# Moving both layer-norm apply steps of the attention phase from the vector engine to the pool engine, with related reordering on the pool, scalar and vector queues

A Trainium2 kernel in raw Bass, reviewed for correctness before it was run.

## The reference

~~~python
import numpy as np
import jax
import jax.numpy as jnp
def _softmax(x, axis=-1):
    return jax.nn.softmax(x, axis=axis)
def _gelu(x):
    return jax.nn.gelu(x, approximate=True)
def _silu(x):
    return jax.nn.silu(x)
def _sigmoid(x):
    return jax.nn.sigmoid(x)
def _layernorm(x, axis=-1, eps=1e-05):
    m = jnp.mean(x, axis=axis, keepdims=True)
    v = jnp.var(x, axis=axis, keepdims=True)
    return (x - m) / jnp.sqrt(v + eps)
def _scatter_add(tgt, idx, src, axis=0):
    return tgt.at[idx].add(src)
def _segment_sum(src, seg, n):
    return jax.ops.segment_sum(src, seg, n)
kernel_name = 'mk_xattn_ffn_d1_seqx_r2_36c7b2'
def setup_inputs(seed: int=0):
    np.random.seed(seed)
    _w = jnp.asarray
    def _rec_inputs():
        import jax
        import jax.numpy as jnp
        _rk = jax.random.key(seed)
        x = -0.0002928 + 1 * jax.random.normal(jax.random.fold_in(_rk, 1), (32, 100, 512), jnp.float32)
        _lenS = 100 - jax.random.randint(jax.random.fold_in(_rk, 7), (32,), 0, max(1, 100 // 4) + 1, jnp.int32)
        _lenS2 = 722 - jax.random.randint(jax.random.fold_in(_rk, 8), (32,), 0, max(1, 722 // 4) + 1, jnp.int32)
        _ctx_1024P = jax.random.normal(jax.random.fold_in(_rk, 11), (32, 16, 512), jnp.float32)
        _ctx_1024c = jax.random.dirichlet(jax.random.fold_in(_rk, 511), 0.3 * jnp.ones((16,), jnp.float32), (32, 722))
        _ctx_1024t = jnp.einsum('bsk,bkd->bsd', _ctx_1024c, _ctx_1024P)
        _ctx_1024t = _ctx_1024t * jax.lax.rsqrt(jnp.mean(jnp.square(_ctx_1024t)) + 1e-12) * 0.953939
        ctx_1024 = -1.39393e-06 + 0.999914 * (_ctx_1024t + 0.3 * jax.random.normal(jax.random.fold_in(_rk, 611), (32, 722, 512), jnp.float32))
        return (x, ctx_1024)
    x, ctx_1024 = _rec_inputs()
    def _L0_xattn_setup():
        import jax, jax.numpy as jnp
        import numpy as np
        D_MODEL = 512
        NHEAD = 16
        D_K = D_MODEL // NHEAD
        key = jax.random.key(seed)
        ks = jax.random.split(key, 8)
        B, S = (2, 1024)
        scale = 1.0 / np.sqrt(D_MODEL)
        return {'Q': jax.random.normal(ks[0], (B, S, D_MODEL), dtype=jnp.float32), 'K': jax.random.normal(ks[1], (B, S, D_MODEL), dtype=jnp.float32), 'V': jax.random.normal(ks[2], (B, S, D_MODEL), dtype=jnp.float32), 'WQ': jax.random.normal(ks[3], (D_MODEL, D_MODEL), dtype=jnp.float32) * scale, 'WK': jax.random.normal(ks[4], (D_MODEL, D_MODEL), dtype=jnp.float32) * scale, 'WV': jax.random.normal(ks[5], (D_MODEL, D_MODEL), dtype=jnp.float32) * scale, 'Wfc': jax.random.normal(ks[6], (D_MODEL, D_MODEL), dtype=jnp.float32) * scale, 'bfc': jax.random.normal(ks[7], (D_MODEL,), dtype=jnp.float32) * 0.01}
    _L0_xattn_all = _L0_xattn_setup()
    _L0_xattn_in = {k: v for k, v in _L0_xattn_all.items() if k in ('WQ', 'WK', 'WV', 'Wfc', 'bfc')}
    del _L0_xattn_all
    def _L0_ffn_setup():
        import jax, jax.numpy as jnp
        import numpy as np
        B, S, D = (4, 2048, 512)
        E, F_EXP = (16, 1024)
        F_C = 2.0
        F_SH = 1024
        key = jax.random.key(seed)
        ks = jax.random.split(key, 8)
        s = 0.02
        return {'hidden_states': jax.random.normal(ks[0], (B, S, D), jnp.float32), 'gate_w': jax.random.normal(ks[1], (E, D), jnp.float32) * s, 'Wg': jax.random.normal(ks[2], (E, F_EXP, D), jnp.float32) * s, 'Wu': jax.random.normal(ks[3], (E, F_EXP, D), jnp.float32) * s, 'Wd': jax.random.normal(ks[4], (E, D, F_EXP), jnp.float32) * s, 'Ws_g': jax.random.normal(ks[5], (F_SH, D), jnp.float32) * s, 'Ws_u': jax.random.normal(ks[6], (F_SH, D), jnp.float32) * s, 'Ws_d': jax.random.normal(ks[7], (D, F_SH), jnp.float32) * s}
    _L0_ffn_all = _L0_ffn_setup()
    _L0_ffn_in = {k: v for k, v in _L0_ffn_all.items() if k in ('gate_w', 'Wg', 'Wu', 'Wd', 'Ws_g', 'Ws_u', 'Ws_d')}
    del _L0_ffn_all
    return {'x': x, 'ctx_1024': ctx_1024, 'L0_xattn_WQ': _L0_xattn_in['WQ'], 'L0_xattn_WK': _L0_xattn_in['WK'], 'L0_xattn_WV': _L0_xattn_in['WV'], 'L0_xattn_Wfc': _L0_xattn_in['Wfc'], 'L0_xattn_bfc': _L0_xattn_in['bfc'], 'L0_ffn_gate_w': _L0_ffn_in['gate_w'], 'L0_ffn_Wg': _L0_ffn_in['Wg'], 'L0_ffn_Wu': _L0_ffn_in['Wu'], 'L0_ffn_Wd': _L0_ffn_in['Wd'], 'L0_ffn_Ws_g': _L0_ffn_in['Ws_g'], 'L0_ffn_Ws_u': _L0_ffn_in['Ws_u'], 'L0_ffn_Ws_d': _L0_ffn_in['Ws_d']}
def reference(x, ctx_1024, L0_xattn_WQ, L0_xattn_WK, L0_xattn_WV, L0_xattn_Wfc, L0_xattn_bfc, L0_ffn_gate_w, L0_ffn_Wg, L0_ffn_Wu, L0_ffn_Wd, L0_ffn_Ws_g, L0_ffn_Ws_u, L0_ffn_Ws_d):
    import jax
    import jax.numpy as jnp
    def _L0_xattn_ref(Q, K, V, WQ, WK, WV, Wfc, bfc):
        import jax, jax.numpy as jnp
        import numpy as np
        D_MODEL = 512
        NHEAD = 16
        D_K = D_MODEL // NHEAD
        B, Sq, _ = Q.shape
        Skv = K.shape[1]
        q = (Q @ WQ.T).reshape(B, Sq, NHEAD, D_K).transpose(0, 2, 1, 3)
        k = (K @ WK.T).reshape(B, Skv, NHEAD, D_K).transpose(0, 2, 1, 3)
        v = (V @ WV.T).reshape(B, Skv, NHEAD, D_K).transpose(0, 2, 1, 3)
        scores = jnp.einsum('bhqd,bhkd->bhqk', q, k) / jnp.sqrt(jnp.float32(D_K))
        causal = jnp.tril(jnp.ones((Sq, Skv), dtype=bool))
        scores = jnp.where(causal, scores, -jnp.inf)
        attn = jax.nn.softmax(scores, axis=-1)
        y = jnp.einsum('bhqk,bhkd->bhqd', attn, v)
        y = y.transpose(0, 2, 1, 3).reshape(B, Sq, D_MODEL)
        return y @ Wfc.T + bfc
    def _L0_ffn_ref(hidden_states, gate_w, Wg, Wu, Wd, Ws_g, Ws_u, Ws_d):
        import jax, jax.numpy as jnp
        import numpy as np
        B, S, D = (4, 2048, 512)
        E, F_EXP = (16, 1024)
        F_C = 2.0
        F_SH = 1024
        b, s, d = hidden_states.shape
        e = gate_w.shape[0]
        cap = int(s * F_C / e)
        logits = jnp.einsum('bsd,ed->bse', hidden_states, gate_w)
        scores = jax.nn.softmax(logits, axis=-1).transpose(0, 2, 1)
        topk_w, topk_idx = jax.lax.top_k(scores, cap)
        x_tok = jnp.take_along_axis(hidden_states[:, None, :, :], topk_idx[..., None], axis=2)
        g = jnp.einsum('becd,efd->becf', x_tok, Wg)
        u = jnp.einsum('becd,efd->becf', x_tok, Wu)
        h = jax.nn.gelu(g, approximate=False) * u
        eo = jnp.einsum('becf,edf->becd', h, Wd) * topk_w[..., None]
        offs = (jnp.arange(b) * s)[:, None, None]
        flat_idx = (topk_idx + offs).reshape(-1)
        flat = jnp.zeros((b * s, d), hidden_states.dtype)
        flat = flat.at[flat_idx].add(eo.reshape(-1, d))
        out = flat.reshape(b, s, d)
        gs = jnp.einsum('bsd,fd->bsf', hidden_states, Ws_g)
        us = jnp.einsum('bsd,fd->bsf', hidden_states, Ws_u)
        shared = jnp.einsum('bsf,df->bsd', jax.nn.gelu(gs, approximate=False) * us, Ws_d)
        return out + shared
    x = x + _L0_xattn_ref(_layernorm(x, axis=-1), ctx_1024, ctx_1024, L0_xattn_WQ, L0_xattn_WK, L0_xattn_WV, L0_xattn_Wfc, L0_xattn_bfc)
    x = x + _L0_ffn_ref(_layernorm(x, axis=-1), L0_ffn_gate_w, L0_ffn_Wg, L0_ffn_Wu, L0_ffn_Wd, L0_ffn_Ws_g, L0_ffn_Ws_u, L0_ffn_Ws_d)
    return x
_drawn_inputs = setup_inputs
def setup_inputs(seed=0):
    import zlib
    import numpy as np
    out = dict(_drawn_inputs(seed))
    spreads = {}
    factors = {'L0_xattn_bfc': 6.631,
     'L0_ffn_gate_w': 5.654,
     'L0_ffn_Wg': 5.364,
     'L0_ffn_Wu': 5.122,
     'L0_ffn_Wd': 5.119,
     'L0_ffn_Ws_g': 6.148,
     'L0_ffn_Ws_u': 5.895,
     'L0_ffn_Ws_d': 5.897}
    for name, (base, spread) in spreads.items():
        noise = np.random.default_rng([zlib.crc32(name.encode()), seed]).standard_normal(out[name].shape)
        drawn = base * np.exp(spread * noise) if base else spread * noise
        out[name] = jnp.asarray(drawn.astype(out[name].dtype))
    for name, factor in factors.items():
        out[name] = (out[name] * factor).astype(out[name].dtype)
    return out
~~~

## The kernel before

This version passed the check below.

Parts that the change does not touch are left out, as marked.

~~~python
from contextlib import ExitStack
import numpy as np
import concourse.bass as bass
from concourse import mybir
P = 128
B, SQ, D = 32, 100, 512
NH = 16
DK = D // NH
KC = D // P
HC = P // DK
TOK = B * SQ
GB = 4
GT = GB * SQ
NG = B // GB
E = 16
F = 1024
FC = F // P
CAP = SQ * 2 // E
SLOTS = B * CAP
XT_N = SLOTS // P
CT = CAP // XT_N
TT = B * E // P
N0 = 512
SH = 1 + (TOK - N0) // SLOTS
EPS = 1e-5
NEG = -1e30
# ... lines 27 to 30 left out
ALU = mybir.AluOpType
ACT = mybir.ActivationFunctionType
AX = mybir.AxisListType
ds = bass.ds
def ge(eng, sem, value):
    if not isinstance(value, int) or value > 0:
        eng.wait_ge(sem, value)
def ge_apart(eng, passed, sem, value):
    ge(eng, sem, value)
    if not isinstance(value, int):
        eng.sem_inc(passed, 1)
class Halves:
    def __init__(self, ctx, nc, name, shape):
        self.hi = ctx.enter_context(nc.sbuf_tensor(name + "_hi", shape, f32r))
        self.lo = ctx.enter_context(nc.sbuf_tensor(name + "_lo", shape, f32r))
# ... lines 46 to 49 left out
def low_part(eng, lo, whole, hi):
    return eng.tensor_tensor(lo, whole, hi.bitcast(f32), ALU.subtract)
def attention(nc, t, logits):
    ctx = ExitStack()
    with ctx:
        def sb(name, shape, dt=f32):
            return ctx.enter_context(nc.sbuf_tensor(name, shape, dt))
        def sem(name):
            return ctx.enter_context(nc.semaphore(name))
        w = {m: Halves(ctx, nc, "w" + m, [P, KC, D]) for m in "kqvo"}
        xin = sb("xin", [SQ, GB, D])
        xn = sb("xn", [SQ, D])
        xT = Halves(ctx, nc, "xT", [P, KC, GT])
        craw = sb("craw", [P, KC, GT])
# ... lines 64 to 71 left out
        xres = sb("xres", [SQ, D])
        x2 = sb("x2", [SQ, 2, D])
        xn2 = sb("xn2", [SQ, D])
        x2T = Halves(ctx, nc, "x2T", [P, KC, GT])
        gate = Halves(ctx, nc, "gate", [P, KC, E])
# ... lines 77 to 83 left out
        stats2 = sb("stats2", [SQ, 2, 6])
        mv1 = sb("mv1", [SQ, 2, 2])
        mv2 = sb("mv2", [SQ, 2, 2])
        half = sb("half", [SQ, 1])
        peak = sb("peak", [SQ, 2, NH])
        total = sb("total", [SQ, 2, NH])
        A = ctx.enter_context(nc.psum_tensor("psA", [P, KC, 512], f32))
        Bk = [ctx.enter_context(nc.psum_tensor(f"psB{i}", [P, 512], f32)) for i in range(2)]
        C = ctx.enter_context(nc.psum_tensor("psC", [P, 512], f32))
        Dk = ctx.enter_context(nc.psum_tensor("psD", [P, 512], f32))
        WS = 2 * len("kqvo")
        WB = 3
# ... lines 96 to 104 left out
        xres_in = sem("xres_in")
        ln1_stats, ln1_mv, ln1_eps, ln1_rstd, xn_done = (sem(s) for s in
            ("ln1_stats", "ln1_mv", "ln1_eps", "ln1_rstd", "xn_done"))
        xt_full, xT_hi, xT_lo = sem("xt_full"), sem("xT_hi_s"), sem("xT_lo_s")
        ctx_hi, ctx_lo = sem("ctx_hi"), sem("ctx_lo")
        B_full, B_act, B_dve = sem("B_full"), sem("B_act"), sem("B_dve")
        kbd_hi, kbd_lo = sem("kbd_hi_s"), sem("kbd_lo_s")
        V_full, v_hi, v_lo = sem("V_full"), sem("v_hi"), sem("v_lo")
        S_full, masked, peaked, shift_done, exped, inverted, normed = (sem(s) for s in
            ("S_full", "masked", "peaked", "shift_done", "exped", "inverted", "normed"))
        PV_full, y_hi, y_lo = sem("PV_full"), sem("y_hi"), sem("y_lo")
        O_full, biased, x2_done = sem("O_full"), sem("biased"), sem("x2_done")
        ln2_stats, ln2_mv, ln2_eps, ln2_rstd, xn2_done = (sem(s) for s in
            ("ln2_stats", "ln2_mv", "ln2_eps", "ln2_rstd", "xn2_done"))
        x2t_full, x2T_hi, x2T_lo = sem("x2t_full"), sem("x2T_hi_s"), sem("x2T_lo_s")
        LG_full, lgT_done, LGt_full, lg_done = (sem(s) for s in
            ("LG_full", "lgT_done", "LGt_full", "lg_done"))
        x2_out = [sem(f"x2_out{i}") for i in range(2)]
        xn2_out = sem("xn2_out")
        x2T_out = sem("x2T_out")
        def stage(j):
# ... lines 126 to 141 left out
        HH = NH // 2
        def groups(eng, step):
# ... lines 144 to 151 left out
            for b in range(3):
                step(NG, b)
        dve_passed, pool_passed, pe_passed = sem("dve_passed"), sem("pool_passed"), sem("pe_passed")
        block = ctx.enter_context(nc.Block())
        @block.sync
        def _(sp):
            def load_x(m, slot):
                sp.dma_start(xin[:, slot, :], t.x[ds(m * SQ, SQ), :]).then_inc(x_in[slot], 16)
            def load_w(j):
                src = t.w["kqvo"[j // 2]].rearrange("(k p) n -> p k n", p=P)
# ... lines 162 to 171 left out
            for j in range(2, WS):
                ge(sp, w_lo, j - WB + 1)
                load_w(j)
                if j == WB:
                    sp.wait_ge(xn_done, 1)
                    load_x(4, 0)
            sp.dma_start(mask[:, :], t.mask).then_inc(consts_in, 16)
# ... lines 179 to 182 left out
            for m in range(5, 8):
                sp.wait_ge(xn_done, m - 3)
                load_x(m, m % GB)
            def step(g, b):
# ... lines 187 to 190 left out
                if has(n + 8) and not (isinstance(g, int) and g >= NG - 2):
                    ge(sp, xn_done, n + 5)
                    load_x(n + 8, b)
                if has(n - 2):
                    sp.wait_ge(x2_done, n - 1)
                    sp.dma_start(t.x2[ds((n - 2) * SQ, SQ), :], x2[:, b % 2, :]).then_inc(x2_out[b % 2], 16)
                    sp.wait_ge(xn2_done, n - 1)
                    sp.dma_start(t.xn2[ds((n - 2) * SQ, SQ), :], xn2[:, :]).then_inc(xn2_out, 16)
                if has(n - 1):
                    ge(sp, x2_done, n - 1)
                    sp.dma_start(xres[:, :], t.x[ds((n - 1) * SQ, SQ), :]).then_inc(xres_in, 16)
                if b == 2 and has(n - 6):
                    sp.wait_ge(x2T_lo, n - 2)
                    for side, dst in ((x2T.hi, t.x2T_hi), (x2T.lo, t.x2T_lo)):
                        sp.dma_start(dst[:, :, ds((g - 1) * GT, GT)], side[:, :, :].bitcast(f32)).then_inc(x2T_out, 16)
            groups(sp, step)
            for i in range(2):
                sp.wait_ge(x2_out[i], 16 * B // 2)
            sp.wait_ge(xn2_out, 16 * B)
            sp.wait_ge(x2T_out, 32 * NG)
        @block.gpsimd
        def _(pool):
            pool.memset(ident[:, :], 0.0).then_inc(setup, 1)
            pool.memset(half[:, :], -0.5).then_inc(setup, 1)
            pool.wait_ge(setup, 2)
            pool.affine_select(out=ident[:, :], in_=ident[:, :], compare_op=ALU.not_equal, fill=1.0,
                               base=0, pattern=[[-1, P]], channel_multiplier=1).then_inc(setup, 1)
            def rstd(mv, slot, stat, eps_done, done, count):
                ge_apart(pool, pool_passed, stat, count)
                var = mv[:, slot, 1:2]
                pool.tensor_scalar(var, var, EPS, None, ALU.add).then_inc(eps_done, 1)
                pool.wait_ge(eps_done, count)
                pool.tensor_tensor(var, var, half[:, :], ALU.pow).then_inc(done, 1)
            def ctx_split(m, b):
                pool.wait_ge(ctx_hi, m + 1)
                s = slice(b * SQ, (b + 1) * SQ)
                low_part(nc.gpsimd, cT.lo[:, :, s], craw[:, :, s], cT.hi[:, :, s]).then_inc(ctx_lo, 1)
            def kbd_split(n, b):
                ge(pool, S_full, n)
                pool.tensor_tensor(kbd.lo[:, :, :].rearrange("p c (j k) -> p c j k", j=HC),
                                   kT.lo[:, :, b * SQ:(b + 1) * SQ].bitcast(f32).unsqueeze(2)
                                   .broadcast_to([P, KC, HC, SQ]),
                                   own[:, :].unsqueeze(1).unsqueeze(3).broadcast_to([P, KC, HC, SQ]),
                                   ALU.mult).then_inc(kbd_lo, 1)
            rstd(mv1, 0, ln1_mv, ln1_eps, ln1_rstd, 1)
            pool.memset(kbd.hi[:, :, :].bitcast(f32), 0.0).then_inc(setup, 1)
            pool.memset(own[:, :], 0.0).then_inc(setup, 1)
            pool.wait_ge(setup, 5)
            pool.affine_select(out=own[:, :], in_=own[:, :], compare_op=ALU.is_ge, fill=1.0, base=-DK,
                               pattern=[[-DK, HC]], channel_multiplier=1).then_inc(setup, 1)
            pool.wait_ge(setup, 6)
            pool.affine_select(out=own[:, :], in_=own[:, :], compare_op=ALU.is_ge, fill=0.0, base=0,
                               pattern=[[-DK, HC]], channel_multiplier=1).then_inc(setup, 1)
            for b in range(GB):
                if b < 2:
                    ctx_split(b, b)
                rstd(mv1, (b + 1) % 2, ln1_mv, ln1_eps, ln1_rstd, b + 2)
            pool.wait_ge(setup, 7)
            pool.wait_ge(B_dve, KC)
            kbd_split(0, 0)
            def normalise(n, b, half):
                heads = slice(half * HH, (half + 1) * HH)
                scores = probs[0:SQ, b % 2, :].rearrange("p (h k) -> p h k", h=NH)[:, heads, :]
                pool.wait_ge(inverted, 2 * n + half + 1)
                pool.tensor_tensor(scores, scores, total[:, b % 2, heads].unsqueeze(2).broadcast_to([SQ, HH, SQ]),
                                   ALU.mult).then_inc(normed, 1)
            def step(g, b):
                n = g * GB + b
                if has(n + 4) and b == 3:
                    ctx_split(n + 4, b)
                if has(n - 2):
                    if isinstance(g, int) and g == 0 and b == 2:
                        pool.wait_ge(consts_in, 32)
                    pool.wait_ge(xres_in, 16 * (n - 1))
                    xr = xres[:, :]
                    pool.tensor_tensor(xr, xr, bias[:, :], ALU.add).then_inc(biased, 1)
                if has(n) and b < GB - 1:
                    kbd_split(n + 1, b + 1)
                if has_next(g, b):
                    pool.wait_ge(B_dve, uses_kq(g, KC - 1))
                    kbd_split(n + 1, 0)
                if has(n):
                    normalise(n, b, 0)
                if has(n - 2):
                    rstd(mv2, b % 2, ln2_mv, ln2_eps, ln2_rstd, n - 1)
                if has(n + 5):
                    rstd(mv1, (b + 1) % 2, ln1_mv, ln1_eps, ln1_rstd, n + 6)
                if has(n + 4) and b < 3:
                    ctx_split(n + 4, b)
                if has(n):
                    normalise(n, b, 1)
            groups(pool, step)
        @block.scalar
        def _(act):
            def copy(out, in_):
                return nc.scalar.activation(out, in_, ACT.Copy)
            def w_split(j):
                act.wait_ge(w_in[j % WB], 16 * (j // WB + 1))
                copy(part(w["kqvo"[j // 2]].hi, j), stage(j)).then_inc(w_hi, 1)
            def xT_split(m, b):
                act.wait_ge(xt_full, m + 1)
                copy(xT.hi[:, :, b * SQ:(b + 1) * SQ], C[:, 0:KC * SQ].rearrange("p (k n) -> p k n", k=KC))\
                    .then_inc(xT_hi, 1)
            def ctx_split(m, b, g):
                if b == 0:
                    act.wait_ge(ctx_in, 16 * (g + 1))
                s = slice(b * SQ, (b + 1) * SQ)
                copy(cT.hi[:, :, s], craw[:, :, s]).then_inc(ctx_hi, 1)
            def kbd_split(n, b):
                for j in range(HC):
                    q = slice(DK * j, DK * (j + 1))
                    last = copy(kbd.hi[q, :, j * SQ:(j + 1) * SQ], kT.hi[q, :, b * SQ:(b + 1) * SQ].bitcast(f32))
                last.then_inc(kbd_hi, 1)
            for b in range(GB):
                ctx_split(b, b, 0)
# ... lines 306 to 319 left out
            for i in range(2 * KC):
                kq_hi(i, i + 1)
                if i == KC - 1:
                    act.wait_ge(B_act, KC)
                    kbd_split(0, 0)
            v_split(0, 0)
            def exponentials(n, b, c):
                if c % 2 == 0:
                    act.wait_ge(shift_done, 2 * n + c // 2 + 1)
                for h in range(c * HC, (c + 1) * HC):
                    scores = probs[0:SQ, b % 2, h * SQ:(h + 1) * SQ]
                    last = nc.scalar.activation(scores, scores, ACT.Exp, bias=peak[:, b % 2, h:h + 1], scale=DK ** -0.5,
                                                accum_out=total[:, b % 2, h:h + 1])
                if c % 2:
                    last.then_inc(exped, 1)
            def p_hi(g, b, c):
                act.wait_ge(B_full, uses_p(g, b, c))
                copy(pT.hi[:, c, :], Bk[c % 2][0:SQ, 0:HC * SQ]).then_inc(B_act, 1)
            def x2T_split(g, b, n):
                act.wait_ge(x2t_full, n - 2)
                o = (b + 1) % GB
                if o == 0 and not (isinstance(g, int) and g == 0):
                    ge(act, x2T_out, 32 * g)
                copy(x2T.hi[:, :, o * SQ:(o + 1) * SQ],
                     C[:, 0:KC * SQ].rearrange("p (k n) -> p k n", k=KC)).then_inc(x2T_hi, 1)
            def logits_turned_in(g):
                act.wait_ge(LG_full, g)
                copy(lgT[:, :], C[0:E, 0:GT]).then_inc(lgT_done, 1)
            def logits_out(g):
                act.wait_ge(LGt_full, g)
                copy(logits[:, ds((g - 1) * GB * E, GB * E)], C[0:SQ, 0:GB * E]).then_inc(lg_done, 1)
            def step(g, b):
                n = g * GB + b
                if has(n + 4) and b == 3:
                    ctx_split(n + 4, b, g + 1)
                if has(n) and b < GB - 1:
                    act.wait_ge(S_full, n + 1)
                    kbd_split(n + 1, b + 1)
                if has(n - 1):
                    ge(act, PV_full, n - 1)
                    for c in (0, 1):
                        p_hi(g, b, c)
                if has(n - 7) and b == 3:
                    logits_turned_in(g)
                if not has_next(g, b) and has(n - 1):
                    for c in (2, 3):
                        p_hi(g, b, c)
                if has(n):
                    exponentials(n, b, 0)
                if has_next(g, b):
                    for i in (0, 1):
                        kq_hi(i, uses_kq(g, i))
                if has(n - 7) and b == 3:
                    logits_out(g)
                if has(n + 4) and b == 3:
                    xT_split(n + 4, b)
                if has_next(g, b):
                    for c in (2, 3):
                        p_hi(g, b, c)
                    exponentials(n, b, 1)
                    for i in (2, 3):
                        kq_hi(i, uses_kq(g, i))
                    act.wait_ge(B_act, uses_kq(g, KC - 1))
                    kbd_split(n + 1, 0)
                if has(n + 4) and b < 3:
                    xT_split(n + 4, b)
                if has(n - 1):
                    act.wait_ge(PV_full, n)
                    ge(act, O_full, n - 1)
                    for j in range(HC):
                        q = slice(DK * j, DK * (j + 1))
# ... lines 391 to 398 left out
                if has(n):
                    exponentials(n, b, 2)
                if has(n + 1):
                    v_split(b + 1, n + 1)
                if has_next(g, b):
                    for i in (6, 7):
                        kq_hi(i, uses_kq(g, i))
                if has(n - 3) and b < 3:
                    x2T_split(g, b, n)
                if has(n + 4) and b < 3:
                    ctx_split(n + 4, b, g + 1)
                if has(n):
                    exponentials(n, b, 3)
                if isinstance(g, int) and g == NG and b == 2:
                    logits_turned_in(g)
                    logits_out(g)
            groups(act, step)
        @block.vector
        def _(dve):
            def w_split(j):
                dve.wait_ge(w_hi, j + 1)
                low_part(nc.vector, part(w["kqvo"[j // 2]].lo, j), stage(j), part(w["kqvo"[j // 2]].hi, j)).then_inc(w_lo, 1)
            def ln1_first(m, slot, g_loads):
                dve.wait_ge(x_in[slot], 16 * g_loads)
                nc.vector.bn_stats(stats1[:, 0, :], xin[:, slot, :]).then_inc(ln1_stats, 1)
                ge(dve, xn_done, m - 1)
                ge_apart(dve, dve_passed, ln1_stats, m + 1)
                nc.vector.bn_aggr(mv1[:, slot % 2, :], stats1[:, 0, :]).then_inc(ln1_mv, 1)
            def ln1_second(m, slot):
                dve.wait_ge(ln1_rstd, m + 1)
                ge(dve, xt_full, m)
                nc.vector.tensor_scalar(xn[:, :], xin[:, slot, :], mv1[:, slot % 2, 0:1],
                                        mv1[:, slot % 2, 1:2], ALU.subtract, ALU.mult).then_inc(xn_done, 1)
            def xT_split(m, b):
                dve.wait_ge(xT_hi, m + 1)
                s = slice(b * SQ, (b + 1) * SQ)
                low_part(nc.vector, xT.lo[:, :, s], C[:, 0:KC * SQ].rearrange("p (k n) -> p k n", k=KC),
                         xT.hi[:, :, s]).then_inc(xT_lo, 1)
            ln1_first(0, 0, 1)
            ln1_second(0, 0)
            for b in (2, 3):
                dve.wait_ge(ctx_hi, b + 1)
                s = slice(b * SQ, (b + 1) * SQ)
                low_part(nc.vector, cT.lo[:, :, s], craw[:, :, s], cT.hi[:, :, s]).then_inc(ctx_lo, 1)
            for b in range(GB):
                w_split(2 * b)
                ln1_first(b + 1, (b + 1) % GB, 1 + (b + 1) // GB)
                w_split(2 * b + 1)
                xT_split(b, b)
                ln1_second(b + 1, (b + 1) % GB)
            dve.wait_ge(gate_hi, 1)
            low_part(nc.vector, gate.lo[:, :, :], gate_raw[:, :, :], gate.hi[:, :, :]).then_inc(gate_lo, 1)
            dve.wait_ge(consts_in, 32)
            def kq_lo(i, use):
                side = kT if i < KC else qT
                dve.wait_ge(B_act, use)
                low_part(nc.vector, side.lo[:, i % KC, :], Bk[i % 2][:, 0:GT], side.hi[:, i % KC, :]).then_inc(B_dve, 1)
            def v_split(b, n):
                dve.wait_ge(v_hi, n + 1)
                low_part(nc.vector, v[b % 2].lo[:, :], Dk[0:SQ, :], v[b % 2].hi[:, :]).then_inc(v_lo, 1)
            for i in range(2 * KC):
                kq_lo(i, i + 1)
            v_split(0, 0)
            def halves(n, b, half):
                heads = slice(half * HH, (half + 1) * HH)
                scores = probs[0:SQ, b % 2, :].rearrange("p (h k) -> p h k", h=NH)[:, heads, :]
                return scores, peak[:, b % 2, heads]
            def masks(g, n, b, half):
                scores, _ = halves(n, b, half)
                chunks = slice(half * KC // 2, (half + 1) * KC // 2)
                if half == 0:
                    dve.wait_ge(S_full, n + 1)
                    if not (isinstance(g, int) and g == 0 and b < 2):
                        dve.wait_ge(B_full, uses_p(g, b - 1, 3) if b else uses_p(g - 1, 3, 3))
                nc.vector.tensor_tensor(
                    scores.rearrange("p (c j) k -> p c j k", j=HC),
                    A[0:SQ, chunks, 0:HC * SQ].rearrange("p c (j k) -> p c j k", j=HC),
                    mask[:, :].unsqueeze(1).unsqueeze(1).broadcast_to([SQ, KC // 2, HC, SQ]),
                    ALU.add).then_inc(masked, 1)
            def peaks(n, b, half):
# ... lines 479 to 481 left out
                dve.wait_ge(peaked, 2 * n + half + 1)
                nc.vector.tensor_scalar(top, top, -DK ** -0.5, None, ALU.mult).then_inc(shift_done, 1)
            def invert(n, b, half):
                heads = slice(half * HH, (half + 1) * HH)
                dve.wait_ge(exped, 2 * n + half + 1)
                nc.vector.reciprocal(total[:, b % 2, heads], total[:, b % 2, heads]).then_inc(inverted, 1)
            def p_lo(g, b, c):
                dve.wait_ge(B_act, uses_p(g, b, c))
                low_part(nc.vector, pT.lo[:, c, :], Bk[c % 2][0:SQ, 0:HC * SQ], pT.hi[:, c, :]).then_inc(B_dve, 1)
            def x2T_split(b, n):
                dve.wait_ge(x2T_hi, n - 2)
                o = (b + 1) % GB
                low_part(nc.vector, x2T.lo[:, :, o * SQ:(o + 1) * SQ],
                         C[:, 0:KC * SQ].rearrange("p (k n) -> p k n", k=KC),
                         x2T.hi[:, :, o * SQ:(o + 1) * SQ]).then_inc(x2T_lo, 1)
            def residual(g, b, n):
                dve.wait_ge(O_full, n - 1)
                dve.wait_ge(biased, n - 1)
                stored = g * 2 + b // 2 - 1
                ge(dve, x2_out[b % 2], 16 * stored)
                nc.vector.tensor_tensor(x2[:, b % 2, :], Dk[0:SQ, :], xres[:, :], ALU.add).then_inc(x2_done, 1)
            def p_los(g, b, cs):
                for c in cs:
                    p_lo(g, b, c)
            def kq_los(g, chunks):
                for i in chunks:
                    kq_lo(i, uses_kq(g, i))
            def step(g, b):
                n = g * GB + b
                nxt = has_next(g, b)
                if has(n):
                    masks(g, n, b, 0)
                if has(n - 1):
                    p_los(g, b, (0, 1))
                if has(n):
                    masks(g, n, b, 1)
                    peaks(n, b, 0)
                if not nxt and has(n - 1):
                    p_los(g, b, (2, 3))
                if not nxt and has(n - 2):
                    residual(g, b, n)
                if has(n):
                    peaks(n, b, 1)
                if nxt:
                    kq_los(g, (0, 1))
                    xT_split(n + 4, b)
                    p_los(g, b, (2, 3))
                if nxt and has(n - 2):
                    residual(g, b, n)
                if nxt:
                    kq_los(g, (2, 3))
                if has(n + 4) and not nxt:
                    xT_split(n + 4, b)
                if nxt:
                    invert(n, b, 0)
                if has(n - 1):
                    for j in range(HC):
                        dve.wait_ge(y_hi, HC * (n - 1) + j + 1)
                        q = slice(DK * j, DK * (j + 1))
                        last = low_part(nc.vector, yT.lo[q, :, :], A[q, :, j * SQ:(j + 1) * SQ], yT.hi[q, :, :])
                    last.then_inc(y_lo, 1)
                if has(n - 2):
                    dve.wait_ge(x2_done, n - 1)
                    nc.vector.bn_stats(stats2[:, 0, :], x2[:, b % 2, :]).then_inc(ln2_stats, 1)
                    ge_apart(dve, dve_passed, ln2_stats, n - 1)
                    nc.vector.bn_aggr(mv2[:, b % 2, :], stats2[:, 0, :]).then_inc(ln2_mv, 1)
                if has(n) and not nxt:
                    invert(n, b, 0)
                if has(n + 5):
                    ln1_first(n + 5, (b + 1) % GB, g + 2 + (b + 1) // GB)
                if nxt:
                    kq_los(g, (4, 5))
                if has(n - 3) and b == 3:
                    x2T_split(b, n)
                if has(n + 1):
                    v_split(b + 1, n + 1)
                if has(n + 5):
                    ln1_second(n + 5, (b + 1) % GB)
                if nxt:
                    kq_los(g, (6, 7))
                if has(n - 2):
                    dve.wait_ge(ln2_rstd, n - 1)
                    ge(dve, x2t_full, n - 2)
                    ge(dve, xn2_out, 16 * (n - 2))
                    nc.vector.tensor_scalar(xn2[:, :], x2[:, b % 2, :], mv2[:, b % 2, 0:1],
                                            mv2[:, b % 2, 1:2], ALU.subtract, ALU.mult).then_inc(xn2_done, 1)
                if has(n - 3) and b < 3:
                    x2T_split(b, n)
                if has(n):
                    invert(n, b, 1)
            groups(dve, step)
        @block.tensor
        def _(pe):
            def turn(src, dst_full):
                for k in range(KC):
                    last = nc.tensor.transpose(C[:, k * SQ:(k + 1) * SQ], src[:, k * P:(k + 1) * P], ident[0:SQ, 0:SQ])
                last.then_inc(dst_full, 1)
            pe.wait_ge(setup, 3)
            for b in range(GB):
                pe.wait_ge(xn_done, b + 1)
                ge(pe, xT_lo, b)
                turn(xn, xt_full)
            def kq(i, use):
                if not isinstance(use, int) or use > 2:
                    pe.wait_ge(B_dve, use - 2)
                weights, moving = (w["k"], cT) if i < KC else (w["q"], xT)
                for k in range(KC):
                    last = product(nc, Bk[i % 2][:, 0:GT], weights, moving,
                                   (slice(None), k, slice((i % KC) * P, (i % KC + 1) * P)),
                                   (slice(None), k, slice(None)), k == 0, k == KC - 1)
                last.then_inc(B_full, 1)
            def values(b):
                tokens = slice(b % GB * SQ, (b % GB + 1) * SQ)
                for k in range(KC):
# ... lines 596 to 617 left out
            def x2_turn(g, b, n):
                pe.wait_ge(xn2_done, n - 2)
                if has(n + 4):
                    pe.wait_ge(xT_lo, n + 5)
                else:
                    ge(pe, x2T_lo, n - 3)
                    ge(pe, lg_done, g if b == 3 else g - 1)
                turn(xn2, x2t_full)
            def router(g, n):
                pe.wait_ge(x2T_lo, GB * g)
# ... lines 628 to 633 left out
            def router_turn(g):
                ge_apart(pe, pe_passed, lgT_done, g)
                for i in range(GB):
                    last = nc.tensor.transpose(C[0:SQ, i * E:(i + 1) * E], lgT[:, i * SQ:(i + 1) * SQ],
                                               ident[0:E, 0:E])
                last.then_inc(LGt_full, 1)
            def x_turn(g, b, n):
                pe.wait_ge(xn_done, n + 5)
                ge(pe, x2T_lo, n - 3)
                if b == 3:
                    ge(pe, lg_done, g)
                turn(xn, xt_full)
            def project(g, b, n):
                if isinstance(g, int) and g == 0 and b == 2:
# ... lines 648 to 657 left out
            def step(g, b):
                n = g * GB + b
                first_group = isinstance(g, int) and g == 0
                if has(n):
# ... lines 662 to 668 left out
                    for c in range(KC):
                        last = product(nc, A[0:SQ, c, 0:HC * SQ], qT, kbd, (slice(None), c, slice(b * SQ, (b + 1) * SQ)),
                                       (slice(None), c, slice(None)), True, True)
                    last.then_inc(S_full, 1)
                if has(n - 1):
                    for c in (0, 1):
# ... lines 675 to 728 left out
def feed_forward(nc, t, logits):
    ctx = ExitStack()
    with ctx:
        def sb(name, shape, dt=f32):
            return ctx.enter_context(nc.sbuf_tensor(name, shape, dt))
        def sem(name):
            return ctx.enter_context(nc.semaphore(name))
        RG, RD = 4, 4
# ... lines 737 to 759 left out
        G = [ctx.enter_context(nc.psum_tensor(f"psG{i}", [P, 512], f32)) for i in range(2)]
        U = [ctx.enter_context(nc.psum_tensor(f"psU{i}", [P, 512], f32)) for i in range(2)]
        Y = [ctx.enter_context(nc.psum_tensor(f"psY{i}", [P, 512], f32)) for i in range(4)]
        X = Y[3]
# ... lines 764 to 775 left out
        gathered = [sem(f"gathered{i}") for i in range(XT_N)]
        xt_full, x_hi, x_lo = sem("xt_full2"), sem("x_hi"), sem("x_lo")
        ident_done = sem("ident_done")
        route = sem("route")
        route_exp, prob_turned, picks, picked = sem("route_exp"), sem("prob_turned"), sem("picks"), sem("picked")
        row_base_in, slots_out = sem("row_base_in"), sem("slots_out")
        ROUTED = 5
# ... lines 783 to 802 left out
        def tiles_before(p):
            return 0 if isinstance(p, int) and p == 0 else p * XT_N + N0 // P - XT_N
        dve_passed, pool_passed, pe_passed = sem("dve_passed"), sem("pool_passed"), sem("pe_passed")
        block = ctx.enter_context(nc.Block())
        @block.sync
# ... lines 808 to 837 left out
        def _(pool):
# ... lines 839 to 843 left out
            def shared(p, par):
                for i in range(spec(p)[1]):
                    ge_apart(pool, pool_passed, base_out[i], 16 * p)
                    pool.dma_start(out_tile[:, i, :], t.x2[ds(shared_row(p) + i * P, P), :]).then_inc(base_in[i], 16)
                if isinstance(p, int) and p == 1:
                    pool.wait_ge(picked, TT)
# ... lines 850 to 863 left out
                for i in range(spec(p)[1]):
                    ge_apart(pool, pool_passed, summed, tiles_before(p) + i + 1)
                    pool.dma_start(t.out[ds(shared_row(p) + i * P, P), :], out_tile[:, i, :]).then_inc(base_out[i], 16)
                if isinstance(p, int) and p == SH - 1:
# ... lines 868 to 871 left out
            def gather(e):
                for i in range(XT_N):
                    ge_apart(pool, pool_passed, gathered[i], 16 * e)
                pool.tensor_copy(idx_gather[:, :].unsqueeze(2), of_expert(idx, e)).then_inc(idx_gather_set, 1)
                ge_apart(pool, pool_passed, idx_gather_set, e + 1)
                for i in range(XT_N):
                    ge_apart(pool, pool_passed, xt_full, XT_N * (e - 1) + i + 1)
                    pool.indirect_dma_start(xg[:, i, :], None, t.xn2,
                                            bass.IndirectOffsetOnAxis(ap=idx_gather[:, i:i + 1], axis=0))\
                        .then_inc(gathered[i], 16)
            def expert(e, par):
                if isinstance(e, int) and e == 0:
                    gather(1)
                if not (isinstance(e, int) and e >= E - 2):
                    gather(e + 2)
                ge_apart(pool, pool_passed, scattered, 16 * XT_N * e)
                pool.tensor_copy(idx_scatter[:, :].unsqueeze(2), of_expert(idx, e)).then_inc(idx_scatter_set, 1)
                ge_apart(pool, pool_passed, idx_scatter_set, e + 1)
                for i in range(XT_N):
                    ge_apart(pool, pool_passed, eo_done, XT_N * e + i + 1)
                    pool.indirect_dma_start(t.out, bass.IndirectOffsetOnAxis(ap=idx_scatter[:, i:i + 1], axis=0),
                                            out_tile[:, i, :], None, compute_op=ALU.add).then_inc(scattered, 16)
# ... lines 894 to 899 left out
        def _(pe):
# ... lines 901 to 937 left out
            def turn_next(e):
                def after(f):
# ... lines 940 to 944 left out
                    for k in range(KC):
                        last = nc.tensor.transpose(X[:, k * P:(k + 1) * P], xg[:, i, k * P:(k + 1) * P], ident[:, :])
                    last.then_inc(xt_full, 1)
                return after
            def turn_probs(f):
# ... lines 950 to 975 left out
        def _(act):
# ... lines 977 to 1010 left out
            def turned(e, par, i):
                act.wait_ge(xt_full, XT_N * e + i + 1)
                copy(xT[par].hi[:, :, i * P:(i + 1) * P], X[:, :].rearrange("p (k n) -> p k n", k=KC)).then_inc(x_hi, 1)
            def shared(p, par):
# ... lines 1015 to 1033 left out
        def _(dve):
# ... lines 1035 to 1043 left out
            dve.wait_ge(route, 1)
            nc.vector.tensor_tensor(prob[:, :, :], lg, wide, ALU.subtract).then_inc(route, 1)
            dve.wait_ge(route_exp, 1)
            nc.vector.tensor_reduce(rstat[:, :], prob[:, :, :], AX.X, ALU.add).then_inc(route, 1)
            dve.wait_ge(route, 3)
            nc.vector.reciprocal(rstat[:, :], rstat[:, :]).then_inc(route, 1)
            dve.wait_ge(route, 4)
            nc.vector.tensor_tensor(prob[:, :, :], prob[:, :, :], wide, ALU.mult).then_inc(route, 1)
            for f in range(2):
                gu_split(0, f)
# ... lines 1054 to 1078 left out
            def ffn(p, par, s, split_next, turn):
                n, _ = spec(p)
                q0 = FC * p
                for f in range(FC):
                    dve.wait_ge(gelu_done, q0 + f + 1)
                    nc.vector.tensor_tensor(hg[:, f % 2, 0:n], U[f % 2][:, 0:n], hg[:, f % 2, 0:n], ALU.mult)\
                        .then_inc(hg_done, 1)
                    dve.wait_ge(h_hi, q0 + f + 1)
# ... lines 1087 to 1116 left out
def build(nc, t):
    nc_ctx = ExitStack()
    with nc_ctx:
        logits = nc_ctx.enter_context(nc.sbuf_tensor("logits", [SQ, B * E], f32))
        attention(nc, t, logits)
        feed_forward(nc, t, logits)
def kernel(x, ctx_1024, L0_xattn_WQ, L0_xattn_WK, L0_xattn_WV, L0_xattn_Wfc, L0_xattn_bfc, L0_ffn_gate_w,
# ... lines 1124 to 1148 left out
    ap = {n: nc.dram_tensor("in_" + n, a.shape, mybir.dt.from_np(a.dtype), kind="ExternalInput").ap()
# ... lines 1150 to 1153 left out
    t.out = nc.dram_tensor("out", (TOK, D), f32, kind="ExternalOutput").ap()
    t.x2 = nc.dram_tensor("after_attention", (TOK, D), f32, kind="Internal").ap()
    t.xn2 = nc.dram_tensor("after_attention_normed", (TOK, D), f32, kind="Internal").ap()
    t.x2T_hi = nc.dram_tensor("normed_turned_hi", (P, KC, TOK), f32, kind="Internal").ap()
    t.x2T_lo = nc.dram_tensor("normed_turned_lo", (P, KC, TOK), f32, kind="Internal").ap()
    t.slot_row = nc.dram_tensor("slot_row", (XT_N * E, P), u32, kind="Internal").ap()
    t.slot_w = nc.dram_tensor("slot_w", (XT_N * E, P), f32, kind="Internal").ap()
# ... lines 1161 to 1164 left out
~~~

## The change

The change takes load off the vector engine by having GpSimd apply the two layer norms: `xn_apply` writes `xn` and `xn2_apply` writes `xn2`, each right after the `rstd` that GpSimd already computes. `ln1_first` moves to the head of the vector step, so the statistics for block n+5 are ready early and GpSimd can normalise that block before the softmax scaling. On the scalar engine the first two probability copies now come before `kbd_split`, so the tensor engine gets its banks back sooner. The arithmetic and the totals of the semaphores that are waited on stay the same.

~~~diff
--- before.py
+++ after.py
@@ -220,8 +220,19 @@
                 var = mv[:, slot, 1:2]
                 pool.tensor_scalar(var, var, EPS, None, ALU.add).then_inc(eps_done, 1)
                 pool.wait_ge(eps_done, count)
                 pool.tensor_tensor(var, var, half[:, :], ALU.pow).then_inc(done, 1)
+            def xn_apply(m, slot):
+                ge_apart(pool, pool_passed, xt_full, m)
+                ge_apart(pool, pool_passed, ln1_rstd, m + 1)
+                pool.tensor_scalar(xn[:, :], xin[:, slot, :], mv1[:, slot % 2, 0:1],
+                                   mv1[:, slot % 2, 1:2], ALU.subtract, ALU.mult).then_inc(xn_done, 1)
+            def xn2_apply(n, b):
+                ge_apart(pool, pool_passed, x2t_full, n - 2)
+                ge_apart(pool, pool_passed, xn2_out, 16 * (n - 2))
+                ge_apart(pool, pool_passed, ln2_rstd, n - 1)
+                pool.tensor_scalar(xn2[:, :], x2[:, b % 2, :], mv2[:, b % 2, 0:1],
+                                   mv2[:, b % 2, 1:2], ALU.subtract, ALU.mult).then_inc(xn2_done, 1)
             def ctx_split(m, b):
                 pool.wait_ge(ctx_hi, m + 1)
                 s = slice(b * SQ, (b + 1) * SQ)
                 low_part(nc.gpsimd, cT.lo[:, :, s], craw[:, :, s], cT.hi[:, :, s]).then_inc(ctx_lo, 1)
@@ -232,8 +243,9 @@
                                    .broadcast_to([P, KC, HC, SQ]),
                                    own[:, :].unsqueeze(1).unsqueeze(3).broadcast_to([P, KC, HC, SQ]),
                                    ALU.mult).then_inc(kbd_lo, 1)
             rstd(mv1, 0, ln1_mv, ln1_eps, ln1_rstd, 1)
+            xn_apply(0, 0)
             pool.memset(kbd.hi[:, :, :].bitcast(f32), 0.0).then_inc(setup, 1)
             pool.memset(own[:, :], 0.0).then_inc(setup, 1)
             pool.wait_ge(setup, 5)
             pool.affine_select(out=own[:, :], in_=own[:, :], compare_op=ALU.is_ge, fill=1.0, base=-DK,
@@ -244,8 +256,9 @@
             for b in range(GB):
                 if b < 2:
                     ctx_split(b, b)
                 rstd(mv1, (b + 1) % 2, ln1_mv, ln1_eps, ln1_rstd, b + 2)
+                xn_apply(b + 1, (b + 1) % GB)
             pool.wait_ge(setup, 7)
             pool.wait_ge(B_dve, KC)
             kbd_split(0, 0)
             def normalise(n, b, half):
@@ -268,14 +281,16 @@
                     kbd_split(n + 1, b + 1)
                 if has_next(g, b):
                     pool.wait_ge(B_dve, uses_kq(g, KC - 1))
                     kbd_split(n + 1, 0)
+                if has(n + 5):
+                    rstd(mv1, (b + 1) % 2, ln1_mv, ln1_eps, ln1_rstd, n + 6)
+                    xn_apply(n + 5, (b + 1) % GB)
                 if has(n):
                     normalise(n, b, 0)
                 if has(n - 2):
                     rstd(mv2, b % 2, ln2_mv, ln2_eps, ln2_rstd, n - 1)
-                if has(n + 5):
-                    rstd(mv1, (b + 1) % 2, ln1_mv, ln1_eps, ln1_rstd, n + 6)
+                    xn2_apply(n, b)
                 if has(n + 4) and b < 3:
                     ctx_split(n + 4, b)
                 if has(n):
                     normalise(n, b, 1)
@@ -351,15 +366,15 @@
             def step(g, b):
                 n = g * GB + b
                 if has(n + 4) and b == 3:
                     ctx_split(n + 4, b, g + 1)
-                if has(n) and b < GB - 1:
-                    act.wait_ge(S_full, n + 1)
-                    kbd_split(n + 1, b + 1)
                 if has(n - 1):
                     ge(act, PV_full, n - 1)
                     for c in (0, 1):
                         p_hi(g, b, c)
+                if has(n) and b < GB - 1:
+                    act.wait_ge(S_full, n + 1)
+                    kbd_split(n + 1, b + 1)
                 if has(n - 7) and b == 3:
                     logits_turned_in(g)
                 if not has_next(g, b) and has(n - 1):
                     for c in (2, 3):
@@ -423,20 +438,14 @@
                 nc.vector.bn_stats(stats1[:, 0, :], xin[:, slot, :]).then_inc(ln1_stats, 1)
                 ge(dve, xn_done, m - 1)
                 ge_apart(dve, dve_passed, ln1_stats, m + 1)
                 nc.vector.bn_aggr(mv1[:, slot % 2, :], stats1[:, 0, :]).then_inc(ln1_mv, 1)
-            def ln1_second(m, slot):
-                dve.wait_ge(ln1_rstd, m + 1)
-                ge(dve, xt_full, m)
-                nc.vector.tensor_scalar(xn[:, :], xin[:, slot, :], mv1[:, slot % 2, 0:1],
-                                        mv1[:, slot % 2, 1:2], ALU.subtract, ALU.mult).then_inc(xn_done, 1)
             def xT_split(m, b):
                 dve.wait_ge(xT_hi, m + 1)
                 s = slice(b * SQ, (b + 1) * SQ)
                 low_part(nc.vector, xT.lo[:, :, s], C[:, 0:KC * SQ].rearrange("p (k n) -> p k n", k=KC),
                          xT.hi[:, :, s]).then_inc(xT_lo, 1)
             ln1_first(0, 0, 1)
-            ln1_second(0, 0)
             for b in (2, 3):
                 dve.wait_ge(ctx_hi, b + 1)
                 s = slice(b * SQ, (b + 1) * SQ)
                 low_part(nc.vector, cT.lo[:, :, s], craw[:, :, s], cT.hi[:, :, s]).then_inc(ctx_lo, 1)
@@ -444,9 +453,8 @@
                 w_split(2 * b)
                 ln1_first(b + 1, (b + 1) % GB, 1 + (b + 1) // GB)
                 w_split(2 * b + 1)
                 xT_split(b, b)
-                ln1_second(b + 1, (b + 1) % GB)
             dve.wait_ge(gate_hi, 1)
             low_part(nc.vector, gate.lo[:, :, :], gate_raw[:, :, :], gate.hi[:, :, :]).then_inc(gate_lo, 1)
             dve.wait_ge(consts_in, 32)
             def kq_lo(i, use):
@@ -508,8 +516,10 @@
                     kq_lo(i, uses_kq(g, i))
             def step(g, b):
                 n = g * GB + b
                 nxt = has_next(g, b)
+                if has(n + 5):
+                    ln1_first(n + 5, (b + 1) % GB, g + 2 + (b + 1) // GB)
                 if has(n):
                     masks(g, n, b, 0)
                 if has(n - 1):
                     p_los(g, b, (0, 1))
@@ -546,26 +556,16 @@
                     ge_apart(dve, dve_passed, ln2_stats, n - 1)
                     nc.vector.bn_aggr(mv2[:, b % 2, :], stats2[:, 0, :]).then_inc(ln2_mv, 1)
                 if has(n) and not nxt:
                     invert(n, b, 0)
-                if has(n + 5):
-                    ln1_first(n + 5, (b + 1) % GB, g + 2 + (b + 1) // GB)
                 if nxt:
                     kq_los(g, (4, 5))
                 if has(n - 3) and b == 3:
                     x2T_split(b, n)
                 if has(n + 1):
                     v_split(b + 1, n + 1)
-                if has(n + 5):
-                    ln1_second(n + 5, (b + 1) % GB)
                 if nxt:
                     kq_los(g, (6, 7))
-                if has(n - 2):
-                    dve.wait_ge(ln2_rstd, n - 1)
-                    ge(dve, x2t_full, n - 2)
-                    ge(dve, xn2_out, 16 * (n - 2))
-                    nc.vector.tensor_scalar(xn2[:, :], x2[:, b % 2, :], mv2[:, b % 2, 0:1],
-                                            mv2[:, b % 2, 1:2], ALU.subtract, ALU.mult).then_inc(xn2_done, 1)
                 if has(n - 3) and b < 3:
                     x2T_split(b, n)
                 if has(n):
                     invert(n, b, 1)
~~~

## The check

The check is the build for the chip, then a run in the instruction-level simulator with its race detector on. The run must end, and the outputs must be finite and agree with the reference within bounds. The ways it can end:

A. it passes
B. a data race: two accesses to the same memory (SBUF, PSUM or DRAM) that nothing orders, a PSUM bank conflict among them
C. a semaphore race: a wait that different increments can meet, or an increment or clear that is not ordered with a wait and can change what the wait sees
D. deadlock or hang: instructions wait on each other for ever, whether the build finds the cycle, the simulator stops, or the run times out
E. NaN or inf turns up in an output or on the way
F. wrong values: finite, but they differ from the reference by more than the check allows
G. a read of memory that was never written or still holds another tile's data, or an access out of bounds
H. the build refuses the kernel: no space, an operand or instruction that the hardware rules do not allow, or a check of the builder such as low-precision accumulation
I. the chip stops the program with an error

## The review, before the run

**xn.** GpSimd now writes it and PE reads it in `turn`. `ge_apart(pool, pool_passed, xt_full, m)` holds block m's write until block m-1 has been turned. PE waits `xn_done, n + 5`. Production is 1 + 4 at start-up plus one per step for n = 0..26, which makes 32.

**xin.** `xn_apply` has no `x_in` wait of its own. The chain is DVE `x_in` wait, `bn_stats`, `ln1_stats`, `bn_aggr`, `ln1_mv`, then the wait in `rstd`. SP reloads a slot after `ge(sp, xn_done, n + 5)`, which now follows both readers.

**mv1.** `ge(dve, xn_done, m - 1)` stands before `bn_aggr`, so block m-2's reader on GpSimd is finished. GpSimd also waits its own `ln1_rstd, m + 1` before reading the variance.

**x2, mv2, stats2.** DVE lost its `ln2_rstd`, `x2t_full` and `xn2_out` waits.
- In step n, `residual` overwrites `x2[:, b % 2, :]`, which GpSimd read in step n-2. DVE first waits `biased, n - 1`, issued by GpSimd in step n.
- In step n-1 GpSimd waited `xn2_out` at 16·(n-3). That store needed `xn_done`'s counterpart `xn2_done` at n-3, raised by the apply of step n-2, so that read is complete.
- The same `biased` wait covers `mv2`, and it covers `stats2` through `rstd`'s wait on `ln2_mv`.

**xn2.** The apply waits for both readers: `x2t_full, n - 2` for PE and `xn2_out, 16 * (n - 2)` for the store. SP has one store in flight, so no other increment can meet that wait.

**PSUM bank C.** GpSimd never touches PSUM. `x_turn` still waits `x2T_lo, n - 3`, and `x2_turn` waits `xT_lo, n + 5`. Neither relied on DVE having produced `xn`.

**Deadlock.**
- In step n GpSimd blocks on `xt_full` n+5 before `normalise(n, b, 0)`. PE's `x_turn` needs `xn_done` n+5, which GpSimd raised in step n-1. The visible PE step turns probabilities of block n-1 only, so nothing visible there needs `normalise(n, ...)`.
- `xn2_apply` blocks on `x2t_full` n-2, which needs `xn2_done` n-2 from step n-1 and `xT_lo` n+5 from ACT and DVE. At b = 3 `ctx_split` is still first on GpSimd, so the next group's products get their input.
- `ln1_first(n + 5)` needs a load from SP step n-3 and `xn_done` n+4 from GpSimd step n-2.
- At start-up `xn_apply(0, 0)` needs no turn, and `load_x(4, 0)` needs only `xn_done` 1 and the `w_lo` 1 that SP waits for ahead of it.
- At the tail, block 31 is normalised in step 26, and `xn2_apply` at n = 33 waits `x2t_full` 31, raised in step 33.

**kbd.hi.** `kbd_split` still follows `S_full, n + 1`. The copies moved ahead of it wait on `PV_full` and `B_full`, and neither depends on the split.

**Numerics and operands.** It is the same two-operation `tensor_scalar` with fp32 `[SQ, 1]` scalars, all in SBUF.

**Least trusted: `stats1[:, 0, :]`.** DVE's `ln1_rstd` wait used to prove `bn_aggr(m-1)` finished before `bn_stats(m)` overwrote its input.
- In the main loop the self-wait on `peaked`, signalled after `bn_aggr`, still covers this.
- At start-up no visible wait does: between `ln1_first(0, 0, 1)` and `ln1_first(1, ...)` stand only `ctx_hi`, `w_hi` and `x_in`. `ge(dve, xn_done, m - 1)` comes after `bn_stats` and reaches back only to m-2.
- This is a write after a read on one engine. The Trainium skill's TensorE page calls the VectorE queue strict FIFO, and its "VectorE: DVE Perf Modes" page reports stale data for read-after-write. Program order should therefore suffice, unless the detector wants a semaphore for every same-engine pair.

A second, smaller doubt is a hidden PE wait that leaned on DVE order through `xn_done`, for instance around bank `Dk`.

Chances: A 0.54, B 0.32, C 0.02, D 0.07, E 0.01, F 0.01, G 0.01, H 0.02, I 0.00.

Forecast: A

## The result

The version failed with a data race.

~~~text
RaceCondition: Single-core race (core 0)
WRITE(stats1) without proper synchronization with prior op READ(stats1) which is DVE instruction #2, but this WRITE is only synchronized with DVE instructions through #1.
Prior Instruction I-1810 : DVE BNStatsAggregate wait:S[ln1_stats]>=1 out=[dt.float32@mv1_set:[[4, 100], [1, 2]]] in=[dt.float32@stats1_set:[[12, 100], [1, 6]]]  update:S[ln1_mv]++1
Current Instruction I-1818 : DVE BNStats wait:S[x_in1]>=16 out=[dt.float32@stats1_set:[[12, 100], [1, 6]]] in=[dt.float32@xin_set+512:[[2048, 100], [1, 512]]]  update:S[ln1_stats]++1
~~~

## The repair

A later version passed the same check. Against the failing version:

~~~diff
--- before.py
+++ after.py
@@ -428,18 +428,19 @@
                     logits_turned_in(g)
                     logits_out(g)
             groups(act, step)
         @block.vector
         def _(dve):
             def w_split(j):
                 dve.wait_ge(w_hi, j + 1)
                 low_part(nc.vector, part(w["kqvo"[j // 2]].lo, j), stage(j), part(w["kqvo"[j // 2]].hi, j)).then_inc(w_lo, 1)
             def ln1_first(m, slot, g_loads):
+                ge(dve, ln1_mv, m)
                 dve.wait_ge(x_in[slot], 16 * g_loads)
                 nc.vector.bn_stats(stats1[:, 0, :], xin[:, slot, :]).then_inc(ln1_stats, 1)
                 ge(dve, xn_done, m - 1)
                 ge_apart(dve, dve_passed, ln1_stats, m + 1)
                 nc.vector.bn_aggr(mv1[:, slot % 2, :], stats1[:, 0, :]).then_inc(ln1_mv, 1)
             def xT_split(m, b):
                 dve.wait_ge(xT_hi, m + 1)
                 s = slice(b * SQ, (b + 1) * SQ)
                 low_part(nc.vector, xT.lo[:, :, s], C[:, 0:KC * SQ].rearrange("p (k n) -> p k n", k=KC),
@@ -501,18 +502,19 @@
                 o = (b + 1) % GB
                 low_part(nc.vector, x2T.lo[:, :, o * SQ:(o + 1) * SQ],
                          C[:, 0:KC * SQ].rearrange("p (k n) -> p k n", k=KC),
                          x2T.hi[:, :, o * SQ:(o + 1) * SQ]).then_inc(x2T_lo, 1)
             def residual(g, b, n):
                 dve.wait_ge(O_full, n - 1)
                 dve.wait_ge(biased, n - 1)
                 stored = g * 2 + b // 2 - 1
                 ge(dve, x2_out[b % 2], 16 * stored)
+                ge(dve, xn2_done, n - 3)
                 nc.vector.tensor_tensor(x2[:, b % 2, :], Dk[0:SQ, :], xres[:, :], ALU.add).then_inc(x2_done, 1)
             def p_los(g, b, cs):
                 for c in cs:
                     p_lo(g, b, c)
             def kq_los(g, chunks):
                 for i in chunks:
                     kq_lo(i, uses_kq(g, i))
             def step(g, b):
                 n = g * GB + b
@@ -545,18 +547,19 @@
                 if nxt:
                     invert(n, b, 0)
                 if has(n - 1):
                     for j in range(HC):
                         dve.wait_ge(y_hi, HC * (n - 1) + j + 1)
                         q = slice(DK * j, DK * (j + 1))
                         last = low_part(nc.vector, yT.lo[q, :, :], A[q, :, j * SQ:(j + 1) * SQ], yT.hi[q, :, :])
                     last.then_inc(y_lo, 1)
                 if has(n - 2):
+                    ge(dve, ln2_mv, n - 2)
                     dve.wait_ge(x2_done, n - 1)
                     nc.vector.bn_stats(stats2[:, 0, :], x2[:, b % 2, :]).then_inc(ln2_stats, 1)
                     ge_apart(dve, dve_passed, ln2_stats, n - 1)
                     nc.vector.bn_aggr(mv2[:, b % 2, :], stats2[:, 0, :]).then_inc(ln2_mv, 1)
                 if has(n) and not nxt:
                     invert(n, b, 0)
                 if nxt:
                     kq_los(g, (4, 5))
                 if has(n - 3) and b == 3:
~~~

## Which parts matter

Each of these was run through the same check:

- only the part of the repair at lines 437 to 437 (from `dve.wait_ge(x_in[slot], 16 * g_loads)`) of the failing version: passed the check
- only the part of the repair at lines 510 to 510 (from `nc.vector.tensor_tensor(x2[:, b % 2, :], Dk[0:SQ, :], xres[:, :], ALU.`) of the failing version: failed with a data race, as before
- only the part of the repair at lines 554 to 554 (from `dve.wait_ge(x2_done, n - 1)`) of the failing version: failed with a data race, as before

## Why

The fault is a write after a read on slot 0 of the tile `stats1`, the only slot that `ln1_first` uses, with both accesses on the vector engine. In `ln1_first`, `bn_stats` writes `stats1[:, 0, :]` and `bn_aggr` reads it. The next call of `ln1_first` writes the same bytes again.

Before the change, `ln1_second` stood between two such calls. It began with `dve.wait_ge(ln1_rstd, m + 1)`. GpSimd raises `ln1_rstd` in `rstd`, after its own wait on `ln1_mv`, and `bn_aggr` raises `ln1_mv` on completion. So that wait told the vector engine that `bn_aggr(m)` had finished before `bn_stats(m + 1)` was issued. The wait was written to protect the read of `mv1`, and it also ordered `stats1`. Moving the apply to GpSimd as `xn_apply` took the wait with it, and at start-up nothing replaced it on the vector engine.

The tool's message fits the first start-up trip:

1. `ln1_first(0, 0, 1)` issues `bn_stats` and then `bn_aggr`, which are DVE instructions #1 and #2. The aggregate carries `ln1_stats` >= 1, which is m + 1 for m = 0. That self-wait is why the engine counts as synchronized through #1.
2. Two context `low_part` calls wait on `ctx_hi`, and `w_split(0)` waits on `w_hi`. By the printed lines, both semaphores come from scalar-engine copies of DMA-loaded data, and neither depends on the aggregate.
3. `ln1_first(1, 1, 1)` waits `x_in1` >= 16 and issues `bn_stats` from `xin` offset 512, which is slot 1. The wait `ge(dve, xn_done, m - 1)` comes after this write, and at m = 1 its value is 0, so it emits nothing.

By the printed lines the next pair has the same gap. Before `bn_stats` for m = 2, `xT_split(0, 0)` proves only that block 0 was normalised, so it reaches `bn_aggr(0)` and not `bn_aggr(1)`. The tool stopped at the first pair, so this one was not reported.

The cure is `ge(dve, ln1_mv, m)` at the head of `ln1_first`. After the calls for 0 to m-1, `ln1_mv` stands at m only when `bn_aggr(m-1)` has completed. At m = 0 the helper emits no wait. The increment is attached to the reading instruction itself, so this is a real order between read and overwrite and does more than quiet the check. It cannot block on another engine's progress beyond what the earlier `bn_aggr` already waited for.

The run with only that line passed. The runs with only `ge(dve, xn2_done, n - 3)` or only `ge(dve, ln2_mv, n - 2)` failed with a data race as before. Those two lines therefore have nothing to do with this fault, and the check does not need them. The order they state for `x2` and `stats2` appears to be carried already by the wait on `biased`.

The passing run with the single line also clears, in this check, the rest of the change: the GpSimd applies, the scalar-engine reorder and the earlier `ln1_first` in the main loop. It does not show whether the main loop needed the new wait, because the line acts there too. The self-wait on `peaked` between two calls suggests that it did not (not run).

## On a chip

Nothing shown proves harm on a chip: three other vector instructions stand between the aggregate and the overwrite, and the Trainium skill's TensorE page calls this engine's queue strict FIFO. The skill's page "VectorE: DVE Perf Modes" measures stale data only for a read after a write with no semaphore, and reports that one intervening instruction removes it; it gives no measurement of a write after a read between two instructions. It is therefore most likely only the checker that objects, but no chip run is shown.

## The review in hindsight

The review named the cause and chose another letter. Under "Least trusted" it has the buffer, the lost `ln1_rstd` wait, the start-up pair and the three waits that do not help. The tool's message confirms the buffer and the pair, and that no wait before the overwrite reached the aggregate.

The step that went wrong is "Program order should therefore suffice, unless the detector wants a semaphore for every same-engine pair." It leaned, without evidence about the detector, towards queue order being accepted for a write after a read.

The version that passed argued against this. There `xn_done` was raised by the vector engine's own `tensor_scalar` in `ln1_second`, which reads `mv1`. The line `ge(dve, xn_done, m - 1)` held the same engine's `bn_aggr` until that read was over, two blocks later. That is a semaphore for a write after a read on one engine. The review cited this line for its reach and, under `mv1`, as a guard for the reader on GpSimd; it did not say that before the change both accesses were on the vector engine. Its own main-loop argument also looked for a completion wait, `peaked`, and did not rest on program order there.

Its other orders held: `x2`, `mv2`, `stats2`, `xn` and the deadlock analysis are consistent with the run in which one added line passed.

## What to carry to other kernels

When an instruction moves to another engine, list every buffer that its waits were ordering, including ones the instruction itself never touches. A wait written for one tile may be the only proof that an earlier reader of another tile has finished. In this check, queue order on one engine did not count as order for a write after a read: the overwrite needed an explicit drain before it or a wait on a semaphore raised by the reading instruction on completion, or by something known to follow that completion. Check the start-up code apart from the steady loop, since waits that cover the loop may not stand there.
